# A change to a kernel

A Trainium2 kernel in raw Bass. Each change is traced through the code before it is run; then its result is given, and at the end why.

## The kernel

This version passes the check below. Parts that the changes do not touch are left out, as marked.

~~~python
from contextlib import ExitStack
import concourse.bass as bass
from concourse import mybir
ALU = mybir.AluOpType
ACT = mybir.ActivationFunctionType
AX = mybir.AxisListType
F32 = mybir.dt.float32
BF16 = mybir.dt.bfloat16
I32 = mybir.dt.int32
P = 128
DEBUG = False
def build(nc, t_in, out, dbg=None):
    N, D = t_in["x"].shape
    E = t_in["src"].shape[0]
    HID = t_in["wqkvs"].shape[1]
    LS, LT = t_in["wlr"].shape[0], t_in["wqkvs"].shape[0]
    FF = t_in["w1t"].shape[2]
    HEADS = 8
    DH = HID // HEADS
    VW = DH + 1
    KV = HID + HEADS * VW
    FC = FF // P
    T = -(-N // P)
    NP = T * P
    LAST = N - (T - 1) * P
    DUMMY = NP
    CH = 8
    CH_LOG = 3
    NB = 4
    GMAX = T + E // CH + NB
    EJ = -(-E // P)
    EL = E - (P - 1) * EJ
# ... lines 33 to 38 stand in the diff
        def sb(name, shape, dt=F32):
            return ctx.enter_context(nc.sbuf_tensor(name, shape, dt))
# ... lines 41 to 44 left out
        def dram(name, shape, dt=F32):
            return nc.dram_tensor(name, shape, dt, kind="Internal").ap()
        src_run = dram("src_run", (2 * E + CH,), I32)
# ... lines 48 to 53 left out
        ident = sb("ident", [P, P])
        upper = sb("upper", [P, P])
        iota64_i = sb("iota64_i", [P, 64], I32)
        iota64 = sb("iota64", [P, 64], BF16)
        iota8 = sb("iota8", [P, CH])
# ... lines 59 to 65 stand in the diff
        inv_cnt = sb("inv_cnt", [P, T])
        chunks_f = sb("chunks_f", [32, 4])
# ... lines 68 to 97 left out
        ids = sb("ids", [P, NB, CH], I32)
        xs = pool_a[:, 0:NB * CH * D].rearrange("p (u s d) -> p u s d", u=NB, s=CH)
        kv = pool_a[:, :].rearrange("p (u s d) -> p u s d", u=NB, s=CH)
        xp = pool_b[:, 0:T * D].rearrange("p (t d) -> p t d", d=D)
        kvn = pool_b[:, :].rearrange("p (t d) -> p t d", d=KV)
        x0 = sb("x0", [P, T, D])
# ... lines 104 to 107 left out
        wlr = sb("wlr", [P, LS, D])
        bl_bc = sb("bl_bc", [P, LS, D])
        floors = sb("floors", [P, LS])
        wi = sb("wi", [D, HID])
        wqkvs = sb("wqkvs", [P, LT, 4 * HID])
        w1 = sb("w1", [P, FF])
# ... lines 114 to 124 stand in the diff
        b1 = sb("b1", [P, FC])
        h_all = sb("h_all", [P, T, HID])
        q_all = sb("q_all", [P, T, HID])
        r_all = sb("r_all", [P, T, HID])
        y_all = sb("y_all", [P, T, D])
        q_t = sb("q_t", [P, HID])
        prod = sb("prod", [P, CH, HID])
# ... lines 132 to 165 stand in the diff
        ids_ld = [sem(f"ids_ld{u}") for u in range(NB)]
        rows_ld = [sem(f"rows_ld{u}") for u in range(NB)]
        def base(eng, t):
            return eng.value_load(meta[0:1, bass.ds(t, 1)], min_val=0, max_val=GMAX)
        def chunk_total(eng):
            return eng.value_load(meta[0:1, T:T + 1], min_val=NB, max_val=GMAX)
        def wait_count(eng, semaphore, count):
            eng.wait_ge(semaphore, count)
            eng.sem_inc(S["past_wait"], 1)
        block = ctx.enter_context(nc.Block())
        @block.sync
        def _(sp):
            sp.dma_start(src_run[0:E].rearrange("(a b) -> a b", a=625),
                         t_in["src"].rearrange("(a b) -> a b", a=625)).then_inc(S["src_ld"], 16)
            sp.dma_start(xtab[0:N, :], t_in["x"]).then_inc(S["src_ld"], 16)
            sp.wait_ge(S["dst_free"], 1)
            sp.dma_start(dst_i[0:P - 1, :], t_in["dst"][0:(P - 1) * EJ].rearrange("(p j) -> p j", j=EJ)).then_inc(S["dst_ld"], 16)
            sp.dma_start(dst_i[P - 1:P, 0:EL], t_in["dst"][(P - 1) * EJ:E].rearrange("(p j) -> p j", p=1)).then_inc(S["dst_ld"], 16)
# ... lines 184 to 192 stand in the diff
                sp.dma_start(tile[:, :, :], t_in[name].rearrange("l k n -> k l n")).then_inc(S["w_ld"], 16)
            for layer in range(LT):
                sp.dma_start(w2[:, layer, :, :], t_in["w2t"][layer].rearrange("(c k) n -> k c n", k=P)).then_inc(S["w_ld"], 16)
# ... lines 196 to 204 stand in the diff
            for i, t in enumerate((key_nat, off_nat, deg_nat)):
                sp.dma_start(natural[i, :].rearrange("(a b) -> a b", b=64), t[:, :]).then_inc(S["nat_st"], 16)
# ... lines 207 to 213 left out
            total = chunk_total(sp)
# ... lines 215 to 227 left out
            def feed(first, last):
                with sp.Fori(first, last) as layer:
# ... lines 230 to 232 left out
                    with sp.Fori(0, total, NB) as g:
                        q = layer * total + g
                        k = q // NB
                        for u in range(NB):
                            wait_count(sp, S["chunk_done"], q + (u + 1))
                            sp.dma_start(ids[:, u, :], slot_ids[bass.ds(g + u, 1), :, :].rearrange("a p s -> (a p) s")).then_inc(ids_ld[u], 16)
                            if u >= 2:
                                wait_count(sp, rows_ld[u - 2], 16 * CH * k + 16 * CH)
                                sp.sem_inc(S["gathered"], 1)
                            else:
                                with sp.If(g > 0):
                                    wait_count(sp, rows_ld[u + NB - 2], 16 * CH * k)
                                    sp.sem_inc(S["gathered"], 1)
                    kl = (layer + 1) * total // NB
                    for u in range(NB - 2, NB):
                        wait_count(sp, rows_ld[u], 16 * CH * kl)
                        sp.sem_inc(S["gathered"], 1)
            sp.sem_inc(S["chunk_done"], NB)
# ... lines 251 to 257 stand in the diff
            nc.gpsimd.iota(diff_i[:, :], pattern=[[1, P]], base=0, channel_multiplier=-1).then_inc(S["const_pool"], 1)
            nc.gpsimd.iota(iota64_i[:, :], pattern=[[1, 64]], base=0, channel_multiplier=0).then_inc(S["const_pool"], 1)
            nc.gpsimd.iota(node_i[:, :], pattern=[[P, T]], base=0, channel_multiplier=1).then_inc(S["const_pool"], 1)
            nc.gpsimd.iota(nodekey_i[:, :], pattern=[[-1, 64]], base=4095, channel_multiplier=-64).then_inc(S["const_pool"], 1)
            pool.wait_ge(S["rec_ready"], 1)
            for t in range(T):
                pool.indirect_dma_start(posrec, bass.IndirectOffsetOnAxis(ap=rank_i[:, t:t + 1], axis=0),
# ... lines 265 to 271 stand in the diff
            pool.wait_ge(S["meta_ready"], 1)
            total = chunk_total(pool)
            runs = src_run.rearrange("(n a) -> n a", a=1)
            with pool.Fori(0, total, NB) as g:
# ... lines 276 to 291 left out
            def store(table, rows, ready, stored, count):
                for t in range(T):
                    wait_count(pool, ready, count * T + (t + 1))
                    pool.indirect_dma_start(table, bass.IndirectOffsetOnAxis(ap=posn[:, t, 0:1], axis=0),
                                            rows[:, t, :], None).then_inc(stored, 16)
                wait_count(pool, stored, count * (16 * T) + 16 * T)
# ... lines 298 to 300 left out
            gather(LS - 1, xtab, xs)
            store(kvtab, kvn, S["kv_ready"], S["kv_st"], 0)
            with pool.Fori(LS, LS + LT - 1) as layer:
                gather(layer, kvtab, kv)
# ... lines 305 to 311 stand in the diff
        @block.vector
        def _(dve):
            nc.vector.memset(dst_i, -1).then_inc(S["dst_free"], 1)
            nc.vector.memset(zeros[:, :], 0.0).then_inc(S["const_dve"], 1)
            nc.vector.memset(floors[:, 0:LS - 1], 0.0)
            nc.vector.memset(floors[:, LS - 1:LS], -3.0e38)
# ... lines 318 to 410 left out
            total = chunk_total(dve)
            with dve.Fori(0, LS) as layer:
                with dve.Fori(0, T) as t:
# ... lines 414 to 428 left out
                    nc.vector.tensor_tensor(part[:, :], p_y[:, 0:D], bl_bc[:, bass.ds(layer, 1), :], ALU.add)
                    dve.drain()
                    nc.vector.tensor_scalar(xp[:, bass.ds(t, 1), :], part[:, :], floors[:, bass.ds(layer, 1)], None, ALU.max)
                    dve.drain().then_inc(S["x_ready"], 1)
            dve.drain()
            flat = x0[:, :, :].rearrange("p t d -> p (t d)")
# ... lines 435 to 444 stand in the diff
            nc.vector.reciprocal(rstd[:, :], std[:, :])
            dve.drain()
            for t in range(T):
# ... lines 448 to 591 stand in the diff
            act.sem_inc(S["ids_stored"], NB)
            with act.Fori(0, T) as t:
                act.drain()
                nc.scalar.activation(run_at[:, :], off_pos[:, bass.ds(t, 1)], ACT.Copy)
                with act.Fori(base(act, t), base(act, t + 1)) as g:
                    wait_count(act, S["ids_stored"], g + 1)
                    act.drain()
                    nc.scalar.activation(run_i[:, bass.ds(g % NB, 1), :], run_at[:, :], ACT.Copy).then_inc(S["run_ready"], 1)
                    nc.scalar.activation(run_at[:, :], run_at[:, :], ACT.Copy, bias=float(CH))
            with act.Fori(0, LS) as layer:
                with act.Fori(0, T) as t:
                    n = layer * T + t
                    wait_count(act, S["catt"], n + 1)
                    nc.scalar.copy(catT[:, :], p_t[:, 0:P]).then_inc(S["catc"], 1)
# ... lines 606 to 652 stand in the diff
            pe.wait_ge(S["const_dve"], 2)
            zb = zeros[:, 0:32].bitcast(BF16)
            pe.sem_inc(S["hot_used"], 2)
            nc.tensor.matmul(p_hist[0:64, 0:64], zb, zb, start=True, stop=False)
            with pe.Fori(0, EJ // (2 * JB)) as i:
                for u in range(2):
                    wait_count(pe, S["hot_ready"], 2 * i + (u + 1))
                    for j in range(JB):
                        mm = nc.tensor.matmul(p_hist[0:64, 0:64], hot_hi[u][:, j, :], hot_lo[u][:, j, :], start=False, stop=False)
                    mm.then_inc(S["hot_used"], 1)
# ... lines 663 to 669 left out
            nc.tensor.transpose(p_t[0:T, 0:P], deg_pos[:, :], ident[:, :]).then_inc(S["degT_done"], 1)
            pe.wait_ge(S["cnt_ready"], 1)
            nc.tensor.matmul(p_y[0:1, 0:T + 1], chunks_f[0:T, 1:2], upper[0:T, 0:T + 1], start=True, stop=True).then_inc(S["base_done"], 1)
            pe.wait_ge(S["w_ld"], W_LOADS)
            with pe.Fori(0, LS) as layer:
                with pe.Fori(0, T) as t:
                    n = layer * T + t
                    wait_count(pe, S["catp"], n + 1)
                    nc.tensor.transpose(p_t[:, 0:P], cat[:, :], ident[:, :]).then_inc(S["catt"], 1)
# ... lines 679 to 723 stand in the diff
    from concourse import mybir as mb
    from concourse.bass_utils import run_bass_kernel_spmd as run
    a = {k: np.asarray(v) for k, v in inputs.items()}
    turned = lambda w: np.swapaxes(w, -1, -2)
# ... lines 728 to 741 left out
    arrays, t_in = {}, {}
    for name, v in given.items():
        v = np.ascontiguousarray(v)
        arrays["in_" + name] = v
        t_in[name] = nc.dram_tensor("in_" + name, v.shape, mb.dt.from_np(v.dtype), kind="ExternalInput").ap()
# ... lines 747 to 751 left out
~~~

## The check

Each version is built for the chip and then run in the instruction-level simulator with its race detector on. The run must end, and the outputs must be finite and agree with the reference within bounds. A version can fail by a data race, a semaphore race, a deadlock, NaN or inf, wrong values, a read of memory that it has not written, or a refusal by the build. The simulator fills memory that was never written with NaN and refuses most reads of bytes that still belong to an earlier tile.

## Change 1, to the kernel above

~~~diff
--- before.py
+++ after.py
@@ -33,6 +33,9 @@
     JB = next(j for j in range(32, 0, -1) if EJ % (2 * j) == 0)
     DEG_CLAMP = 4095.0
     NEG = -1.0e30
+    ZW = 512
+    Z_STORES = 16 * (3 + -(-((E + CH) // ZW) // P))
+    G = next(g for g in (5, 4, 3, 2, 1) if T % g == 0)
     W_LOADS = 16 * (2 + LT + 2 + 1 + 6 + 2)
     ctx = ExitStack()
     with ctx:
@@ -59,7 +62,7 @@
         node_i = sb("node_i", [P, T], I32)
         nodekey_i = sb("nodekey_i", [64, 64], I32)
         nodekey = sb("nodekey", [64, 64])
-        zeros = sb("zeros", [P, 1024])
+        zeros = sb("zeros", [P, ZW])
         posn = sb("posn", [P, T, 4], I32)
         deg_pos = sb("deg_pos", [P, T])
         off_pos = sb("off_pos", [P, T])
@@ -114,11 +117,12 @@
         w2 = sb("w2", [P, LT, FC, HID])
         wo = sb("wo", [P, D])
         bi_bc = sb("bi_bc", [P, HID])
-        bqkvs_bc = sb("bqkvs_bc", [P, LT, 4 * HID])
+        ones_row = sb("ones_row", [1, P])
+        bqkvs_row = sb("bqkvs_row", [1, LT, 4 * HID])
+        b2_row = sb("b2_row", [1, LT, HID])
         wbeta_bc = sb("wbeta_bc", [P, LT, 3 * HID])
         lng_bc = sb("lng_bc", [P, LT, HID])
         lnb_bc = sb("lnb_bc", [P, LT, HID])
-        b2_bc = sb("b2_bc", [P, LT, HID])
         bo_bc = sb("bo_bc", [P, D])
         b1_row = sb("b1_row", [LT * FC, P])
         b1_all = sb("b1_all", [P, LT * FC])
@@ -132,34 +136,37 @@
         empty = sb("empty", [P, CH])
         score = sb("score", [P, HEADS, CH + 1])
         top = sb("top", [P, HEADS])
-        delta = sb("delta", [P, HEADS, CH + 1])
-        expo = sb("expo", [P, HEADS, CH + 1])
-        wv = sb("wv", [P, CH + 1, HEADS * VW])
-        acc = sb("acc", [P, HEADS * VW])
-        rden = sb("rden", [P, HEADS])
-        tri = sb("tri", [P, 3 * HID])
-        triw = sb("triw", [P, 3 * HID])
-        gate = sb("gate", [P, 4])
-        y = sb("y", [P, HID])
-        stats = sb("stats", [P, 6])
+        delta = sb("delta", [P, 2, HEADS, CH + 1])
+        expo = sb("expo", [P, 2, HEADS, CH + 1])
+        wv = sb("wv", [P, 2, CH + 1, HEADS * VW])
+        acc = sb("acc", [P, G, HEADS * VW])
+        rden = sb("rden", [P, G, HEADS])
+        tri = sb("tri", [P, G, 3, HID])
+        gate = sb("gate", [P, 4, G])
+        y = sb("y", [P, G, HID])
+        stats = sb("stats", [P, T, 6])
         mv = sb("mv", [P, T, 2])
         std = sb("std", [P, T])
         rstd = sb("rstd", [P, T])
-        h1 = sb("h1", [P, HID])
-        h1T = sb("h1T", [P, P])
-        gT = sb("gT", [P, FC, P])
-        hs = sb("hs", [P, HID])
-        hT = sb("hT", [P, P])
-        xs1 = sb("xs1", [P, D])
-        xT = sb("xT", [D, P])
-        tmp = sb("tmp", [P, HID])
+        h1 = sb("h1", [P, G, HID])
+        hs = sb("hs", [P, G, HID])
+        turned_work = sb("turned_work", [P, 2 * G * P + 2 * FC * P])
+        h1T = turned_work[:, 0:G * P]
+        hT = turned_work[:, G * P:2 * G * P]
+        gT = turned_work[:, 2 * G * P:].rearrange("p (u c k) -> p u c k", u=2, c=FC)
+        triw = turned_work[:, 0:G * 3 * HID].rearrange("p (i f) -> p i f", i=G)
         psum = [ps(f"psum{i}") for i in range(8)]
-        p_hist, p_t, p_y, p_q, p_f1, p_f2, p_t2 = psum[0:7]
+        p_hist, p_t, p_y = psum[0:3]
+        p_turn = psum[0:2]
+        p_wide = psum[2:4]
+        p_f2 = psum[4:6]
+        p_acc = psum[6]
+        p_t2 = psum[7]
         names = """const_pool const_dve dst_free dst_ld src_ld zero_st hot_ready hot_used hist_done
             pre_ready pre_done nat_ready nat_st nat_ld nat_ldb nat_turned rec_ready rec_st pos_ld deg_ready degT_done
             cnt_ready base_done meta_ready run_ready raw_in ids_ready ids_stored xgath xgot
             chunk_done gathered x_ready x_st w_ld w_free catp catt catc mm_done y_free
-            out_ready out_st past_wait ones_ready b1_done b1_used w1_ld kv_ready kv_st d_ready e_done z_ready z_done var_ready std_done h1_ready h1_turned h1T_ready f1_done g_done f2_done hs_ready hs_turned hT_ready proj_done x1_ready x1_turned xT_ready hi_done hi_ready gelu_done fvar_ready fstd_done dbg_s""".split()
+            out_ready out_st past_wait ones_ready b1_done b1_used w1_ld kv_ready kv_st d_ready e_done z_ready z_done var_ready std_done h1_ready h1_turned h1T_ready f1_done g_done f2_done hs_ready hs_turned hT_ready proj_done x1_ready x1_turned xT_ready hi_done hi_ready gelu_done fvar_ready fstd_done h_saved w_ready sum_done acc_saved o_done dbg_s""".split()
         S = {n: sem(n) for n in names}
         raw_ld = [sem(f"raw_ld{u}") for u in range(NB)]
         ids_st = [sem(f"ids_st{u}") for u in range(NB)]
@@ -184,9 +191,11 @@
             sp.wait_ge(S["const_dve"], 1)
             zi = zeros[:, :].bitcast(I32)
             n_tail = E + CH
-            rows = n_tail // 1024
-            sp.dma_start(src_run[E:E + rows * 1024].rearrange("(p j) -> p j", j=1024), zi[0:rows, :]).then_inc(S["zero_st"], 16)
-            sp.dma_start(src_run[E + rows * 1024:2 * E + CH].rearrange("(p j) -> p j", p=1), zi[0:1, 0:n_tail - rows * 1024]).then_inc(S["zero_st"], 16)
+            rows = n_tail // ZW
+            for r in range(0, rows, P):
+                m = min(P, rows - r)
+                sp.dma_start(src_run[E + r * ZW:E + (r + m) * ZW].rearrange("(p j) -> p j", j=ZW), zi[0:m, :]).then_inc(S["zero_st"], 16)
+            sp.dma_start(src_run[E + rows * ZW:2 * E + CH].rearrange("(p j) -> p j", p=1), zi[0:1, 0:n_tail - rows * ZW]).then_inc(S["zero_st"], 16)
             sp.dma_start(xtab[N:NP + 1, :], zeros[0:NP + 1 - N, 0:D]).then_inc(S["zero_st"], 16)
             sp.dma_start(kvtab[DUMMY:DUMMY + 1, :], zeros[0:1, 0:KV]).then_inc(S["zero_st"], 16)
             for tile, name in ((wlr, "wlr"), (wqkvs, "wqkvs")):
@@ -196,9 +205,11 @@
             for tile, name in ((wi, "wi"), (wo, "wo")):
                 sp.dma_start(tile[:, :], t_in[name]).then_inc(S["w_ld"], 16)
             sp.dma_start(b1_row[:, :], t_in["b1"].rearrange("l (c k) -> (l c) k", k=P)).then_inc(S["w_ld"], 16)
-            for tile, name in ((bl_bc, "bl"), (bqkvs_bc, "bqkvs"), (wbeta_bc, "wbeta"), (lng_bc, "lng"), (lnb_bc, "lnb"), (b2_bc, "b2")):
+            for tile, name in ((bl_bc, "bl"), (wbeta_bc, "wbeta"), (lng_bc, "lng"), (lnb_bc, "lnb")):
                 flat = t_in[name].rearrange("(a l) n -> a (l n)", a=1)
                 sp.dma_start(tile[:, :, :].rearrange("p l n -> p (l n)"), flat.partition_broadcast(P)).then_inc(S["w_ld"], 16)
+            for tile, name in ((bqkvs_row, "bqkvs"), (b2_row, "b2")):
+                sp.dma_start(tile[:, :, :], t_in[name].rearrange("(a l) n -> a l n", a=1)).then_inc(S["w_ld"], 16)
             for tile, name in ((bi_bc, "bi"), (bo_bc, "bo")):
                 sp.dma_start(tile[:, :], t_in[name].partition_broadcast(P)).then_inc(S["w_ld"], 16)
             sp.wait_ge(S["nat_ready"], 1)
@@ -251,7 +262,6 @@
             feed(0, LS)
             sp.sem_inc(S["f1_done"], 1)
             feed(LS, LS + LT)
-            sp.wait_ge(S["out_ready"], T)
             sp.wait_ge(S["out_st"], 16 * T)
         @block.gpsimd
         def _(pool):
@@ -265,7 +275,7 @@
                                         rec[:, t, :], None).then_inc(S["rec_st"], 16)
             pool.wait_ge(S["pos_ld"], 16)
             pool.wait_ge(S["src_ld"], 32)
-            pool.wait_ge(S["zero_st"], 64)
+            pool.wait_ge(S["zero_st"], Z_STORES)
             for t in range(T):
                 pool.indirect_dma_start(x0[:, t, :], None, xtab,
                                         bass.IndirectOffsetOnAxis(ap=posn[:, t, 0:1], axis=0)).then_inc(S["xgath"], 16)
@@ -305,7 +315,7 @@
                 scatter(layer, kvtab, kvn, S["kv_ready"], S["kv_st"], layer - (LS - 1))
             gather(LS + LT - 1, kvtab, kv)
             for t in range(T):
-                pool.wait_ge(S["out_ready"], t + 1)
+                pool.wait_ge(S["out_ready"], t // G + 1)
                 m = P if t < T - 1 else LAST
                 pool.indirect_dma_start(out, bass.IndirectOffsetOnAxis(ap=posn[0:m, t, 0:1], axis=0),
                                         y_all[0:m, t, :], None).then_inc(S["out_st"], 16)
@@ -435,10 +445,11 @@
             nc.vector.tensor_tensor(flat, flat, xp.rearrange("p t d -> p (t d)"), ALU.add)
             dve.drain()
             for t in range(T):
-                nc.vector.bn_stats(stats[:, :], x0[:, t, :])
-                dve.drain()
-                nc.vector.bn_aggr(mv[:, t, :], stats[:, :])
-                dve.drain()
+                nc.vector.bn_stats(stats[:, t, :], x0[:, t, :])
+            dve.drain()
+            for t in range(T):
+                nc.vector.bn_aggr(mv[:, t, :], stats[:, t, :])
+            dve.drain()
             nc.vector.tensor_scalar(std[:, :], mv[:, :, 1], 1e-5, None, ALU.add)
             dve.drain().then_inc(S["var_ready"], 1)
             dve.wait_ge(S["std_done"], 1)
@@ -448,144 +459,150 @@
                 nc.vector.tensor_scalar(x0[:, t, :], x0[:, t, :], mv[:, t, 0:1], rstd[:, t:t + 1], ALU.subtract, ALU.mult)
             dve.drain()
             nc.vector.memset(kvn[:, :, :], 1.0)
+            nc.vector.memset(ones_row[:, :], 1.0)
+            dve.drain().then_inc(S["ones_ready"], 1)
             dve.wait_ge(S["b1_done"], 1)
-            nc.vector.tensor_copy(b1_all[:, :], p_t2[:, 0:LT * FC]).then_inc(S["b1_used"], 1)
-            def project(t, layer, n):
-                def add(dst, c, src=None):
-                    bias = bqkvs_bc[:, bass.ds(layer, 1), c * HID:(c + 1) * HID]
-                    return nc.vector.tensor_tensor(dst, p_q[:, c * HID:(c + 1) * HID], bias, ALU.add)
-                wait_count(dve, S["proj_done"], n + 1)
-                add(tmp[:, :], 0)
-                add(kvn[:, bass.ds(t, 1), 0:HID], 1)
-                vals = kvn[:, bass.ds(t, 1), HID:KV].rearrange("p a (h w) -> p (a h) w", w=VW)[:, :, 0:DH]
-                nc.vector.tensor_tensor(vals, p_q[:, 2 * HID:3 * HID].rearrange("p (h w) -> p h w", w=DH),
-                                        bqkvs_bc[:, bass.ds(layer, 1), 2 * HID:3 * HID].rearrange("p a (h w) -> p (a h) w", w=DH), ALU.add)
-                add(r_all[:, bass.ds(t, 1), :], 3)
-                dve.drain()
-                nc.vector.tensor_scalar(q_all[:, bass.ds(t, 1), :], tmp[:, :], float(DH) ** -0.5, None, ALU.mult)
-                dve.drain().then_inc(S["kv_ready"], 1)
-            with dve.Fori(0, T) as t:
-                dve.drain()
-                nc.vector.tensor_copy(xs1[:, :], x0[:, bass.ds(t, 1), :]).then_inc(S["x1_ready"], 1)
-                wait_count(dve, S["hi_done"], t + 1)
-                nc.vector.tensor_tensor(y[:, :], p_y[:, 0:HID], bi_bc[:, :], ALU.add).then_inc(S["hi_ready"], 1)
-                wait_count(dve, S["gelu_done"], t + 1)
-                nc.vector.tensor_copy(h_all[:, bass.ds(t, 1), :], hs[:, :])
-                project(t, 0, t)
-            def attend(t, layer):
-                dve.drain()
-                nc.vector.tensor_copy(q_t[:, :], q_all[:, bass.ds(t, 1), :])
-                nc.vector.memset(score[:, :, CH], NEG)
-                nc.vector.memset(acc[:, :], 0.0)
-                with dve.Fori(base(dve, t), base(dve, t + 1)) as g:
-                    q = (layer + LS) * total + g
-                    ql = layer * total + g
-                    u = g % NB
-                    wait_count(dve, S["gathered"], q + 1)
+            nc.vector.tensor_copy(b1_all[:, :], p_t2[:, 0:LT * FC])
+            dve.drain().then_inc(S["b1_used"], 1)
+            with dve.Fori(0, T // G) as j:
+                nc.vector.tensor_copy(y[:, :, 0:D], x0[:, bass.ds(j * G, G), :])
+                dve.drain().then_inc(S["x1_ready"], 1)
+                for i in range(G):
+                    wait_count(dve, S["hi_done"], j * G + (i + 1))
+                    nc.vector.tensor_tensor(h1[:, i, :], p_f2[i // 4][:, i % 4 * P:(i % 4 + 1) * P], bi_bc[:, :], ALU.add)
+                dve.drain().then_inc(S["hi_ready"], 1)
+                wait_count(dve, S["hs_ready"], j + 1)
+                nc.vector.tensor_copy(h_all[:, bass.ds(j * G, G), :], hs[:, :, :])
+                dve.drain().then_inc(S["h_saved"], 1)
+            def scores(g, ql, layer):
+                u = g % NB
+                wait_count(dve, S["gathered"], LS * total + ql + 1)
+                dve.drain()
+                nc.vector.tensor_tensor(prod[:, :, :], kv[:, bass.ds(u, 1), :, 0:HID].rearrange("p u s d -> p (u s) d"),
+                                        q_t[:, :].unsqueeze(1).to_broadcast((P, CH, HID)), ALU.mult)
+                nc.vector.tensor_scalar(empty[:, :], ids[:, bass.ds(u, 1), :], float(DUMMY), NEG, ALU.is_equal, ALU.mult)
+                dve.drain()
+                nc.vector.tensor_reduce(score[:, :, 0:CH].rearrange("p h s -> p s h"),
+                                        prod[:, :, :].rearrange("p s (h d) -> p s h d", d=DH), AX.X, ALU.add)
+                dve.drain()
+                nc.vector.tensor_tensor(score[:, :, 0:CH], score[:, :, 0:CH],
+                                        empty[:, :].unsqueeze(1).to_broadcast((P, HEADS, CH)), ALU.add)
+                dve.drain()
+                nc.vector.tensor_reduce(top[:, :], score[:, :, :], AX.X, ALU.max)
+                dve.drain()
+                nc.vector.tensor_tensor(delta[:, bass.ds(g % 2, 1), :, :].rearrange("p a h s -> p (a h) s"), score[:, :, :],
+                                        top[:, :].unsqueeze(2).to_broadcast((P, HEADS, CH + 1)), ALU.subtract).then_inc(S["d_ready"], 1)
+                dve.drain()
+                nc.vector.tensor_copy(score[:, :, CH], top[:, :])
+            def weigh(g, ql):
+                u, v = g % NB, g % 2
+                wait_count(dve, S["e_done"], ql + 1)
+                nc.vector.tensor_tensor(wv[:, bass.ds(v, 1), 0:CH, :].rearrange("p a s (h w) -> p (a s) h w", w=VW),
+                                        kv[:, bass.ds(u, 1), :, HID:KV].rearrange("p u s (h w) -> p (u s) h w", w=VW),
+                                        expo[:, bass.ds(v, 1), :, 0:CH].rearrange("p a h s -> p (a s) h").unsqueeze(3).to_broadcast((P, CH, HEADS, VW)),
+                                        ALU.mult).then_inc(S["chunk_done"], 1)
+                wait_count(dve, S["sum_done"], ql + 1)
+                nc.vector.tensor_tensor(wv[:, bass.ds(v, 1), CH, :].rearrange("p a (h w) -> p (a h) w", w=VW),
+                                        p_acc[:, 0:HEADS * VW].rearrange("p (h w) -> p h w", w=VW),
+                                        expo[:, bass.ds(v, 1), :, CH:CH + 1].rearrange("p a h s -> p (a h) s").to_broadcast((P, HEADS, VW)),
+                                        ALU.mult).then_inc(S["w_ready"], 1)
+            def attend(j, layer):
+                first = base(dve, j * G)
+                with dve.Fori(j * G, j * G + G) as t:
                     dve.drain()
-                    nc.vector.tensor_tensor(prod[:, :, :], kv[:, bass.ds(u, 1), :, 0:HID].rearrange("p u s d -> p (u s) d"),
-                                            q_t[:, :].unsqueeze(1).to_broadcast((P, CH, HID)), ALU.mult)
-                    nc.vector.tensor_scalar(empty[:, :], ids[:, bass.ds(u, 1), :], float(DUMMY), NEG, ALU.is_equal, ALU.mult)
-                    dve.drain()
-                    nc.vector.tensor_reduce(score[:, :, 0:CH].rearrange("p h s -> p s h"),
-                                            prod[:, :, :].rearrange("p s (h d) -> p s h d", d=DH), AX.X, ALU.add)
-                    dve.drain()
-                    nc.vector.tensor_tensor(score[:, :, 0:CH], score[:, :, 0:CH],
-                                            empty[:, :].unsqueeze(1).to_broadcast((P, HEADS, CH)), ALU.add)
-                    dve.drain()
-                    nc.vector.tensor_reduce(top[:, :], score[:, :, :], AX.X, ALU.max)
-                    dve.drain()
-                    nc.vector.tensor_tensor(delta[:, :, :], score[:, :, :],
-                                            top[:, :].unsqueeze(2).to_broadcast((P, HEADS, CH + 1)), ALU.subtract).then_inc(S["d_ready"], 1)
-                    wait_count(dve, S["e_done"], ql + 1)
-                    nc.vector.tensor_copy(score[:, :, CH], top[:, :])
-                    nc.vector.tensor_tensor(wv[:, 0:CH, :].rearrange("p s (h w) -> p s h w", w=VW),
-                                            kv[:, bass.ds(u, 1), :, HID:KV].rearrange("p u s (h w) -> p (u s) h w", w=VW),
-                                            expo[:, :, 0:CH].rearrange("p h s -> p s h").unsqueeze(3).to_broadcast((P, CH, HEADS, VW)),
-                                            ALU.mult).then_inc(S["chunk_done"], 1)
-                    nc.vector.tensor_tensor(wv[:, CH, :].rearrange("p (h w) -> p h w", w=VW),
-                                            acc[:, :].rearrange("p (h w) -> p h w", w=VW),
-                                            expo[:, :, CH:CH + 1].to_broadcast((P, HEADS, VW)), ALU.mult)
-                    dve.drain()
-                    nc.vector.tensor_reduce(acc[:, :], wv[:, :, :].rearrange("p s f -> p f s"), AX.X, ALU.add)
-                dve.drain()
-            def finish(t, layer, n):
-                accw = acc[:, :].rearrange("p (h w) -> p h w", w=VW)
-                nc.vector.tensor_scalar(rden[:, :], accw[:, :, DH], 1e-16, None, ALU.add)
-                nc.vector.tensor_copy(tri[:, HID:2 * HID], r_all[:, bass.ds(t, 1), :])
-                dve.drain()
-                nc.vector.reciprocal(rden[:, :], rden[:, :])
-                dve.drain()
-                nc.vector.tensor_tensor(tri[:, 0:HID].rearrange("p (h w) -> p h w", w=DH), accw[:, :, 0:DH],
-                                        rden[:, :].unsqueeze(2).to_broadcast((P, HEADS, DH)), ALU.mult)
-                dve.drain()
-                nc.vector.tensor_tensor(tri[:, 2 * HID:3 * HID], tri[:, 0:HID], tri[:, HID:2 * HID], ALU.subtract)
-                dve.drain()
-                nc.vector.tensor_tensor(triw[:, :], tri[:, :], wbeta_bc[:, bass.ds(layer, 1), :], ALU.mult)
-                dve.drain()
-                nc.vector.tensor_reduce(gate[:, 0:1], triw[:, :], AX.X, ALU.add)
+                    nc.vector.tensor_copy(q_t[:, :], q_all[:, bass.ds(t, 1), :])
+                    nc.vector.memset(score[:, :, CH], 2 * NEG)
+                    with dve.Fori(base(dve, t), base(dve, t + 1)) as g:
+                        ql = layer * total + g
+                        scores(g, ql, layer)
+                        with dve.If(g > first):
+                            weigh(g + (2 * NB - 1), ql - 1)
+                last = base(dve, j * G + G)
+                weigh(last + (2 * NB - 1), layer * total + last - 1)
+            def gate_and_norm(j, layer, m):
+                ts = bass.ds(j * G, G)
+                wait_count(dve, S["acc_saved"], m * G + (G + 1))
+                accw = acc[:, :, :].rearrange("p i (h w) -> p i h w", w=VW)
+                nc.vector.tensor_scalar(rden[:, :, :], accw[:, :, :, DH], 1e-16, None, ALU.add)
+                nc.vector.tensor_copy(tri[:, :, 1, :], r_all[:, ts, :])
+                dve.drain()
+                nc.vector.reciprocal(rden[:, :, :], rden[:, :, :])
+                dve.drain()
+                for i in range(G):
+                    nc.vector.tensor_tensor(tri[:, i, 0, :].rearrange("p (h w) -> p h w", w=DH), accw[:, i, :, 0:DH],
+                                            rden[:, i, :].unsqueeze(2).to_broadcast((P, HEADS, DH)), ALU.mult)
+                dve.drain()
+                nc.vector.tensor_tensor(tri[:, :, 2, :], tri[:, :, 0, :], tri[:, :, 1, :], ALU.subtract)
+                nc.vector.tensor_tensor(y[:, :, :], tri[:, :, 0, :], h_all[:, ts, :], ALU.add)
+                dve.drain()
+                nc.vector.tensor_tensor(triw[:, :, :], tri[:, :, :, :].rearrange("p i c f -> p i (c f)"),
+                                        wbeta_bc[:, bass.ds(layer, 1), :].to_broadcast((P, G, 3 * HID)), ALU.mult)
+                dve.drain()
+                nc.vector.tensor_reduce(gate[:, 0, :], triw[:, :, :], AX.X, ALU.add)
                 dve.drain().then_inc(S["z_ready"], 1)
-                wait_count(dve, S["z_done"], n + 1)
-                nc.vector.tensor_scalar(gate[:, 2:3], gate[:, 1:2], 1.0, None, ALU.add)
-                dve.drain()
-                nc.vector.reciprocal(gate[:, 2:3], gate[:, 2:3])
-                dve.drain()
-                nc.vector.tensor_scalar(gate[:, 3:4], gate[:, 2:3], -1.0, None, ALU.mult)
-                dve.drain()
-                nc.vector.scalar_tensor_tensor(out=y[:, :], in0=tri[:, 2 * HID:3 * HID], scalar=gate[:, 3:4], in1=tri[:, 0:HID],
-                                               op0=ALU.mult, op1=ALU.add)
-                dve.drain()
-                nc.vector.tensor_tensor(y[:, :], y[:, :], h_all[:, bass.ds(t, 1), :], ALU.add)
-                dve.drain()
-                norm(y, n + 1)
-                nc.vector.tensor_scalar(tmp[:, :], y[:, :], mv[:, 0, 0:1], rstd[:, 0:1], ALU.subtract, ALU.mult)
-                dve.drain()
-                nc.vector.tensor_tensor(tmp[:, :], tmp[:, :], lng_bc[:, bass.ds(layer, 1), :], ALU.mult)
-                dve.drain()
-                nc.vector.tensor_tensor(h1[:, :], tmp[:, :], lnb_bc[:, bass.ds(layer, 1), :], ALU.add)
+                wait_count(dve, S["z_done"], m + 1)
+                nc.vector.tensor_scalar(gate[:, 2, :], gate[:, 1, :], -1.0, -1.0, ALU.mult, ALU.add)
+                dve.drain()
+                nc.vector.reciprocal(gate[:, 3, :], gate[:, 2, :])
+                dve.drain()
+                for i in range(G):
+                    nc.vector.scalar_tensor_tensor(out=y[:, i, :], in0=tri[:, i, 2, :], scalar=gate[:, 3, i:i + 1], in1=y[:, i, :],
+                                                   op0=ALU.mult, op1=ALU.add)
+                dve.drain()
+                for i in range(G):
+                    nc.vector.bn_stats(stats[:, i, :], y[:, i, :])
+                dve.drain()
+                for i in range(G):
+                    nc.vector.bn_aggr(mv[:, i, :], stats[:, i, :])
+                dve.drain()
+                nc.vector.tensor_scalar(std[:, 0:G], mv[:, 0:G, 1], 1e-5, None, ALU.add)
+                dve.drain().then_inc(S["var_ready"], 1)
+                wait_count(dve, S["std_done"], m + 2)
+                nc.vector.reciprocal(rstd[:, 0:G], std[:, 0:G])
+                dve.drain()
+                for i in range(G):
+                    nc.vector.tensor_scalar(y[:, i, :], y[:, i, :], mv[:, i, 0:1], rstd[:, i:i + 1], ALU.subtract, ALU.mult)
+                dve.drain()
+                nc.vector.tensor_tensor(y[:, :, :], y[:, :, :], lng_bc[:, bass.ds(layer, 1), :].to_broadcast((P, G, HID)), ALU.mult)
+                dve.drain()
+                nc.vector.tensor_tensor(h1[:, :, :], y[:, :, :], lnb_bc[:, bass.ds(layer, 1), :].to_broadcast((P, G, HID)), ALU.add)
                 dve.drain().then_inc(S["h1_ready"], 1)
-                wait_count(dve, S["f2_done"], n + 1)
-                nc.vector.tensor_tensor(tmp[:, :], p_f2[:, 0:HID], b2_bc[:, bass.ds(layer, 1), :], ALU.add)
-                dve.drain()
-                nc.vector.tensor_tensor(hs[:, :], tmp[:, :], h1[:, :], ALU.add)
+            def new_states(j, m):
+                for i in range(G):
+                    wait_count(dve, S["f2_done"], m * G + (i + 1))
+                    nc.vector.tensor_tensor(hs[:, i, :], p_f2[i // 4][:, i % 4 * P:(i % 4 + 1) * P], h1[:, i, :], ALU.add)
                 dve.drain().then_inc(S["hs_ready"], 1)
-            def norm(v, count):
-                nc.vector.bn_stats(stats[:, :], v[:, :])
-                dve.drain()
-                nc.vector.bn_aggr(mv[:, 0, :], stats[:, :])
-                dve.drain()
-                nc.vector.tensor_scalar(std[:, 0:1], mv[:, 0, 1:2], 1e-5, None, ALU.add)
-                dve.drain().then_inc(S["var_ready"], 1)
-                wait_count(dve, S["std_done"], count + 1)
-                nc.vector.reciprocal(rstd[:, 0:1], std[:, 0:1])
-                dve.drain()
-            with dve.Fori(0, LT - 1) as layer:
-                with dve.Fori(0, T) as t:
-                    n = layer * T + t
-                    attend(t, layer)
-                    finish(t, layer, n)
-                    nc.vector.tensor_copy(h_all[:, bass.ds(t, 1), :], hs[:, :])
-                    project(t, layer + 1, n + T)
-            with dve.Fori(0, T) as t:
-                n = (LT - 1) * T + t
-                attend(t, LT - 1)
-                finish(t, LT - 1, n)
-                wait_count(dve, S["proj_done"], n + T + 1)
-                nc.vector.tensor_tensor(xs1[:, :], p_q[:, 0:D], bo_bc[:, :], ALU.add)
-                dve.drain()
-                nc.vector.tensor_tensor(xs1[:, :], xs1[:, :], x0[:, bass.ds(t, 1), :], ALU.add)
-                dve.drain()
-                nc.vector.bn_stats(stats[:, :], xs1[:, :])
-                dve.drain()
-                nc.vector.bn_aggr(mv[:, 0, :], stats[:, :])
-                dve.drain()
-                nc.vector.tensor_scalar(std[:, 0:1], mv[:, 0, 1:2], 1e-5, None, ALU.add)
+                nc.vector.tensor_copy(h_all[:, bass.ds(j * G, G), :], hs[:, :, :])
+                dve.drain().then_inc(S["h_saved"], 1)
+            def output(j):
+                for i in range(G):
+                    wait_count(dve, S["o_done"], j * G + (i + 1))
+                    nc.vector.tensor_tensor(y[:, i, 0:D], p_f2[i // 4][:, i % 4 * P:i % 4 * P + D], bo_bc[:, :], ALU.add)
+                dve.drain()
+                nc.vector.tensor_tensor(y[:, :, 0:D], y[:, :, 0:D], x0[:, bass.ds(j * G, G), :], ALU.add)
+                dve.drain()
+                for i in range(G):
+                    nc.vector.bn_stats(stats[:, i, :], y[:, i, 0:D])
+                dve.drain()
+                for i in range(G):
+                    nc.vector.bn_aggr(mv[:, i, :], stats[:, i, :])
+                dve.drain()
+                nc.vector.tensor_scalar(std[:, 0:G], mv[:, 0:G, 1], 1e-5, None, ALU.add)
                 dve.drain().then_inc(S["fvar_ready"], 1)
-                wait_count(dve, S["fstd_done"], t + 1)
-                nc.vector.reciprocal(rstd[:, 0:1], std[:, 0:1])
-                dve.drain()
-                nc.vector.tensor_scalar(y_all[:, bass.ds(t, 1), :], xs1[:, :], mv[:, 0, 0:1], rstd[:, 0:1], ALU.subtract, ALU.mult)
+                wait_count(dve, S["fstd_done"], j + 1)
+                nc.vector.reciprocal(rstd[:, 0:G], std[:, 0:G])
+                dve.drain()
+                for i in range(G):
+                    nc.vector.tensor_scalar(y_all[:, bass.ds(j * G + i, 1), :], y[:, i, 0:D], mv[:, i, 0:1], rstd[:, i:i + 1], ALU.subtract, ALU.mult)
                 dve.drain().then_inc(S["out_ready"], 1)
+            with dve.Fori(0, LT) as layer:
+                with dve.Fori(0, T // G) as j:
+                    m = layer * (T // G) + j
+                    attend(j, layer)
+                    gate_and_norm(j, layer, m)
+                    new_states(j, m)
+                    with dve.If(layer == LT - 1):
+                        output(j)
         @block.scalar
         def _(act):
             act.wait_ge(S["meta_ready"], 1)
@@ -606,47 +623,67 @@
             act.wait_ge(S["var_ready"], 1)
             nc.scalar.activation(std[:, :], std[:, :], ACT.Sqrt)
             act.drain().then_inc(S["std_done"], 1)
-            def copy_state(n):
-                wait_count(act, S["hs_turned"], n + 1)
-                nc.scalar.copy(hT[:, :], p_t[:, 0:P])
-                act.drain().then_inc(S["hT_ready"], 1)
-            with act.Fori(0, T) as t:
-                wait_count(act, S["x1_turned"], t + 1)
-                nc.scalar.copy(xT[:, :], p_t[0:D, 0:P]).then_inc(S["xT_ready"], 1)
-                wait_count(act, S["hi_ready"], t + 1)
-                nc.scalar.activation(hs[:, :], y[:, :], ACT.Gelu)
-                act.drain()
-                act.sem_inc(S["gelu_done"], 1)
-                act.sem_inc(S["hs_ready"], 1)
-                copy_state(t)
+            def turned(src, dst, name_in, name_out, m):
+                for i in range(G):
+                    wait_count(act, S[name_in], m * G + (i + 1))
+                    nc.scalar.copy(dst[:, i * P:(i + 1) * P], src[i % 2][:, 0:P]).then_inc(S[name_out], 1)
+            def projections(j, n0):
+                for i in range(G):
+                    wait_count(act, S["proj_done"], n0 + (i + 1))
+                    ts = bass.ds(j * G + i, 1)
+                    p = p_wide[i % 2]
+                    nc.scalar.activation(q_all[:, ts, :], p[:, 0:HID], ACT.Copy, scale=float(DH) ** -0.5)
+                    nc.scalar.activation(kvn[:, ts, 0:HID], p[:, HID:2 * HID], ACT.Copy)
+                    nc.scalar.activation(kvn[:, ts, HID:KV].rearrange("p a (h w) -> p (a h) w", w=VW)[:, :, 0:DH],
+                                         p[:, 2 * HID:3 * HID].rearrange("p (h w) -> p h w", w=DH), ACT.Copy)
+                    nc.scalar.activation(r_all[:, ts, :], p[:, 3 * HID:4 * HID], ACT.Copy)
+                    act.drain().then_inc(S["kv_ready"], 1)
+            with act.Fori(0, T // G) as j:
+                for i in range(G):
+                    wait_count(act, S["x1_turned"], j * G + (i + 1))
+                    nc.scalar.copy(h1T[0:D, i * P:(i + 1) * P], p_turn[i % 2][0:D, 0:P]).then_inc(S["xT_ready"], 1)
+                wait_count(act, S["hi_ready"], j + 1)
+                nc.scalar.activation(hs[:, :, :], h1[:, :, :], ACT.Gelu)
+                act.drain().then_inc(S["hs_ready"], 1)
+                turned(p_turn, hT, "hs_turned", "hT_ready", j)
+                projections(j, j * G)
             act.wait_ge(S["b1_used"], 1)
             total = chunk_total(act)
             with act.Fori(0, LT) as layer:
                 act.drain()
                 nc.scalar.copy(b1[:, :], b1_all[:, bass.ds(layer * FC, FC)])
-                with act.Fori(0, T) as t:
-                    n = layer * T + t
-                    with act.Fori(base(act, t), base(act, t + 1)) as g:
-                        wait_count(act, S["d_ready"], layer * total + g + 1)
-                        nc.scalar.activation(expo[:, :, :], delta[:, :, :], ACT.Exp)
-                        act.drain().then_inc(S["e_done"], 1)
-                    wait_count(act, S["z_ready"], n + 1)
-                    nc.scalar.activation(gate[:, 1:2], gate[:, 0:1], ACT.Exp, scale=-1.0)
+                with act.Fori(0, T // G) as j:
+                    m = layer * (T // G) + j
+                    for i in range(G):
+                        t = j * G + i
+                        with act.Fori(base(act, t), base(act, t + 1)) as g:
+                            wait_count(act, S["d_ready"], layer * total + g + 1)
+                            v = bass.ds(g % 2, 1)
+                            nc.scalar.activation(expo[:, v, :, :].rearrange("p a h s -> p (a h s)"),
+                                                 delta[:, v, :, :].rearrange("p a h s -> p (a h s)"), ACT.Exp)
+                            act.drain().then_inc(S["e_done"], 1)
+                        wait_count(act, S["sum_done"], layer * total + base(act, t + 1) + 1)
+                        nc.scalar.copy(acc[:, i, :], p_acc[:, 0:HEADS * VW]).then_inc(S["acc_saved"], 1)
+                    wait_count(act, S["z_ready"], m + 1)
+                    nc.scalar.activation(gate[:, 1, :], gate[:, 0, :], ACT.Exp, scale=-1.0)
                     act.drain().then_inc(S["z_done"], 1)
-                    wait_count(act, S["var_ready"], n + 2)
-                    nc.scalar.activation(std[:, 0:1], std[:, 0:1], ACT.Sqrt)
+                    wait_count(act, S["var_ready"], m + 2)
+                    nc.scalar.activation(std[:, 0:G], std[:, 0:G], ACT.Sqrt)
                     act.drain().then_inc(S["std_done"], 1)
-                    wait_count(act, S["h1_turned"], n + 1)
-                    nc.scalar.copy(h1T[:, :], p_t2[:, 0:P])
-                    act.drain().then_inc(S["h1T_ready"], 1)
-                    wait_count(act, S["f1_done"], n + 2)
-                    for c in range(FC):
-                        nc.scalar.activation(gT[:, c, :], p_f1[:, c * P:(c + 1) * P], ACT.Gelu, bias=b1[:, c:c + 1])
-                    act.drain().then_inc(S["g_done"], 1)
-                    copy_state(n + T)
-                    with act.If(layer == LT - 1):
-                        wait_count(act, S["fvar_ready"], t + 1)
-                        nc.scalar.activation(std[:, 0:1], std[:, 0:1], ACT.Sqrt)
+                    turned(p_turn, h1T, "h1_turned", "h1T_ready", m)
+                    for i in range(G):
+                        wait_count(act, S["f1_done"], m * G + (i + 2))
+                        if i >= 2:
+                            wait_count(act, S["f2_done"], m * G + (i - 1))
+                        for c in range(FC):
+                            nc.scalar.activation(gT[:, i % 2, c, :], p_wide[i % 2][:, c * P:(c + 1) * P], ACT.Gelu, bias=b1[:, c:c + 1])
+                        act.drain().then_inc(S["g_done"], 1)
+                    turned(p_turn, hT, "hs_turned", "hT_ready", m + T // G)
+                    with act.If(layer < LT - 1):
+                        projections(j, m * G + T)
+                    with act.Else():
+                        wait_count(act, S["fvar_ready"], j + 1)
+                        nc.scalar.activation(std[:, 0:G], std[:, 0:G], ACT.Sqrt)
                         act.drain().then_inc(S["fstd_done"], 1)
         @block.tensor
         def _(pe):
@@ -679,45 +716,70 @@
                     wait_count(pe, S["catc"], n + 1)
                     nc.tensor.matmul(p_y[:, 0:D], catT[:, :], wlr[:, bass.ds(layer, 1), :], start=True, stop=True).then_inc(S["mm_done"], 1)
             nc.tensor.transpose(p_t2[:, 0:LT * FC], b1_row[:, :], ident[0:LT * FC, 0:LT * FC]).then_inc(S["b1_done"], 1)
-            def state_out(layer, n):
-                wait_count(pe, S["hs_ready"], n + 1)
-                nc.tensor.transpose(p_t[:, 0:P], hs[:, :], ident[:, :]).then_inc(S["hs_turned"], 1)
-                wait_count(pe, S["hT_ready"], n + 1)
-                nc.tensor.matmul(p_q[:, :], hT[:, :], wqkvs[:, bass.ds(layer, 1), :], start=True, stop=True).then_inc(S["proj_done"], 1)
-            with pe.Fori(0, T) as t:
-                wait_count(pe, S["x1_ready"], t + 1)
-                nc.tensor.transpose(p_t[0:D, 0:P], xs1[:, :], ident[:, :]).then_inc(S["x1_turned"], 1)
-                wait_count(pe, S["xT_ready"], t + 1)
-                nc.tensor.matmul(p_y[:, 0:HID], xT[:, :], wi[:, :], start=True, stop=True).then_inc(S["hi_done"], 1)
-                state_out(0, t)
-            def feed_forward(n):
-                wait_count(pe, S["h1_ready"], n + 1)
-                nc.tensor.transpose(p_t2[:, 0:P], h1[:, :], ident[:, :]).then_inc(S["h1_turned"], 1)
-                wait_count(pe, S["h1T_ready"], n + 1)
+            pe.wait_ge(S["ones_ready"], 1)
+            pe.sem_inc(S["acc_saved"], 1)
+            nc.tensor.matmul(p_acc[:, 0:HEADS * VW], ident[:, :], zeros[:, 0:HEADS * VW], start=True, stop=True).then_inc(S["sum_done"], 1)
+            def turn(states, name_in, name_out, copied, m, rows=P):
+                wait_count(pe, S[name_in], m + 1)
+                for i in range(G):
+                    if i >= 2:
+                        wait_count(pe, S[copied], m * G + (i - 1))
+                    nc.tensor.transpose(p_turn[i % 2][0:rows, 0:P], states[:, i, 0:rows], ident[:, :]).then_inc(S[name_out], 1)
+            def project(layer, m):
+                turn(hs, "hs_ready", "hs_turned", "hT_ready", m)
+                for i in range(G):
+                    wait_count(pe, S["hT_ready"], m * G + (i + 1))
+                    if i >= 2:
+                        wait_count(pe, S["kv_ready"], m * G + (i - 1))
+                    nc.tensor.matmul(p_wide[i % 2][:, :], ones_row[:, :], bqkvs_row[:, bass.ds(layer, 1), :], start=True, stop=False)
+                    nc.tensor.matmul(p_wide[i % 2][:, :], hT[:, i * P:(i + 1) * P], wqkvs[:, bass.ds(layer, 1), :],
+                                     start=False, stop=True).then_inc(S["proj_done"], 1)
+            def column(i, width):
+                return p_f2[i // 4][:, i % 4 * P:i % 4 * P + width]
+            with pe.Fori(0, T // G) as j:
+                turn(y, "x1_ready", "x1_turned", "xT_ready", j, rows=D)
+                for i in range(G):
+                    wait_count(pe, S["xT_ready"], j * G + (i + 1))
+                    nc.tensor.matmul(column(i, HID), h1T[0:D, i * P:(i + 1) * P], wi[:, :], start=True, stop=True).then_inc(S["hi_done"], 1)
+                project(0, j)
+            def outer(i, layer, m):
+                wait_count(pe, S["g_done"], m * G + (i + 1))
+                nc.tensor.matmul(column(i, HID), ones_row[:, :], b2_row[:, bass.ds(layer, 1), :], start=True, stop=False)
                 for c in range(FC):
-                    mm = nc.tensor.matmul(p_f1[:, c * P:(c + 1) * P], w1[:, c * P:(c + 1) * P], h1T[:, :], start=True, stop=True)
-                mm.then_inc(S["f1_done"], 1)
-                wait_count(pe, S["g_done"], n + 1)
-            def feed_forward_out(layer):
-                for c in range(FC):
-                    mm = nc.tensor.matmul(p_f2[:, 0:HID], gT[:, c, :], w2[:, bass.ds(layer, 1), c, :], start=(c == 0), stop=(c == FC - 1))
+                    mm = nc.tensor.matmul(column(i, HID), gT[:, i % 2, c, :], w2[:, bass.ds(layer, 1), c, :], start=False, stop=(c == FC - 1))
                 mm.then_inc(S["f2_done"], 1)
-            with pe.Fori(0, LT - 1) as layer:
+            total = chunk_total(pe)
+            with pe.Fori(0, LT) as layer:
                 wait_count(pe, S["w1_ld"], 16 * layer + 16)
-                with pe.Fori(0, T) as t:
-                    n = layer * T + t
-                    feed_forward(n)
-                    feed_forward_out(layer)
-                    state_out(layer + 1, n + T)
-            pe.wait_ge(S["w1_ld"], 16 * LT)
-            with pe.Fori(0, T) as t:
-                n = (LT - 1) * T + t
-                feed_forward(n)
-                feed_forward_out(LT - 1)
-                wait_count(pe, S["hs_ready"], n + T + 1)
-                nc.tensor.transpose(p_t[:, 0:P], hs[:, :], ident[:, :]).then_inc(S["hs_turned"], 1)
-                wait_count(pe, S["hT_ready"], n + T + 1)
-                nc.tensor.matmul(p_q[:, 0:D], hT[:, :], wo[:, :], start=True, stop=True).then_inc(S["proj_done"], 1)
+                with pe.Fori(0, T // G) as j:
+                    m = layer * (T // G) + j
+                    with pe.Fori(j * G, j * G + G) as t:
+                        wait_count(pe, S["acc_saved"], layer * T + t + 1)
+                        with pe.Fori(base(pe, t), base(pe, t + 1)) as g:
+                            wait_count(pe, S["w_ready"], layer * total + g + 1)
+                            for s in range(CH + 1):
+                                mm = nc.tensor.matmul(p_acc[:, 0:HEADS * VW], ident[:, :], wv[:, bass.ds(g % 2, 1), s, :],
+                                                      start=(s == 0), stop=(s == CH))
+                            mm.then_inc(S["sum_done"], 1)
+                    turn(h1, "h1_ready", "h1_turned", "h1T_ready", m)
+                    for i in range(G):
+                        if i >= 2:
+                            wait_count(pe, S["g_done"], m * G + (i - 1))
+                        wait_count(pe, S["h1T_ready"], m * G + (i + 1))
+                        for c in range(FC):
+                            mm = nc.tensor.matmul(p_wide[i % 2][:, c * P:(c + 1) * P], w1[:, c * P:(c + 1) * P], h1T[:, i * P:(i + 1) * P],
+                                                  start=True, stop=True)
+                        mm.then_inc(S["f1_done"], 1)
+                        if i:
+                            outer(i - 1, layer, m)
+                    outer(G - 1, layer, m)
+                    with pe.If(layer < LT - 1):
+                        project((layer + 1).with_bounds(min_val=1, max_val=LT - 1), m + T // G)
+                    with pe.Else():
+                        turn(hs, "hs_ready", "hs_turned", "hT_ready", m + T // G)
+                        for i in range(G):
+                            wait_count(pe, S["hT_ready"], (m + T // G) * G + (i + 1))
+                            nc.tensor.matmul(column(i, D), hT[:, i * P:(i + 1) * P], wo[:, :], start=True, stop=True).then_inc(S["o_done"], 1)
 def kernel(**inputs):
     import numpy as np
     import concourse.bacc as bacc
~~~

### Trace

1. The hunks in order.
- Constants: `ZW = 512`, `Z_STORES`, and `G`, the largest of 5..1 dividing T.
- Buffers: `zeros` shrinks to 512 columns. `bqkvs_row`, `b2_row` and `ones_row` replace broadcast tiles. Work tiles gain a G dimension, `delta`, `expo` and `wv` gain two slots, and `turned_work` holds h1T, hT, gT and triw.
- PSUM: `p_hist, p_t, p_y` = banks 0-2, `p_turn` = 0-1, `p_wide` = 2-3, `p_f2` = 4-5, `p_acc` = 6, `p_t2` = 7.
- SP: zero stores loop, row loads, `out_ready` wait dropped. Pool: `Z_STORES`, `t // G + 1`.
- DVE, ACT, PE: attention pipelined, summation moved to PE, projections evacuated by ACT.

2. Zero stores. `Z_STORES = 16 * (3 + ceil(((E+CH)//ZW)/P))`. The loop issues ceil(rows/P) stores, plus the tail, xtab and kvtab: three more. The counts agree. The tail reads `zi[0:1, 0:n_tail - rows*ZW]`, under 512 columns. The kvtab store needs KV <= 512: the one-bank output `p_wide[:, :]` puts HID at 128 (4*HID = 512), so KV = 128+8*17 = 264. It fits.

3. `W_LOADS = 16*(2+LT+2+1+6+2)`. Issued: 2, LT, 2, 1, then 4+2, then 2. It agrees. `ones_row` is written by DVE and drained into `ones_ready`, and PE has `pe.wait_ge(S["ones_ready"], 1)` before its use. Does the omitted code also increment `ones_ready`? The name is in the old list with no printed use, so that cannot be settled here.

4. G. T is not printed. G <= 5 and PSUM column i needs i//4 in {0,1}: `p_f2` has two banks, enough. triw needs G*3*HID = 384G columns inside 256G+2*FC*128. With FC from `p_f1` of 512 columns: FC <= 4. G=5, FC=4: 1920 against 2304. G=5, FC=2: 1920 against 1792, which would not hold the slice. FF is unprinted; a one-bank `p_wide` fits FC=4, and FF = 4*HID = 512 would be natural.

5. Aliasing of triw over h1T, hT, gT. DVE writes triw in `gate_and_norm(j)`, after waiting `acc_saved` at m*G+G+1. The prior group's readers: h1T read by f1 matmuls, hT by projections or, in the last layer, by the `wo` matmuls, gT by `outer`. DVE had waited all `f2_done` of the prior group in `new_states`, covering h1T and gT. hT is read by PE in `project` of group m-1, or in the last layer by its `wo` matmuls, after DVE's hs_ready. After a group below the last layer, the `acc_saved` copy by ACT comes after ACT's `projections(j, ...)`, which waited `proj_done` for all G tiles; after one in the last layer, DVE itself waited `o_done` for all G tiles in `output`. So hT's readers are done. For triw read completion against ACT writing h1T: ACT waits `h1_turned`, which follows `h1_ready`, after the reduce was drained. Closed.

6. First-group h1T use. Opening loop: ACT writes h1T[0:D] for j+1 after `x1_turned`, while hi matmuls of j finished before `hi_ready`. ACT waited `hi_ready` j. Closed. First `attend` triw against opening hT: ACT order through `proj_done` again covers it.

7. h1 in the opening loop: DVE writes h1 for j+1 after `hi_done` at (j+1)*G+1. ACT's Gelu of j read h1; DVE waited `hs_ready` j+1. Closed. y: the copy for j+1 overwrites y read by transposes of j; `hi_done` for all i of j follows `x1_turned` through ACT. Closed. hs: Gelu of j+1 overwrites hs read by DVE's `h_all` copy and by the transposes of j. The transposes were waited in `turned(... "hs_turned")`. For DVE's copy: ACT waits `hi_ready` j+2, incremented by DVE after draining the copy. Closed.

8. hs in the main loop. `new_states` on DVE writes hs for m after `f2_done`. Readers of the previous hs are transposes `hs_turned` and DVE's own copy into `h_all`, which was drained; f2 follows the transposes in PE order, and completions are in order as the Trainium skill states for matmuls. ACT's path also covers them. Closed.

9. PSUM p_turn, banks 0-1. `turn` writes i, waiting `copied` at m*G+i-1 for i>=2; this means copy i-2 done. For i = 0, 1 the previous users are the last copies of the prior turn. `turn(hs)` after x1: PE waited `xT_ready` for all G. After `turn(h1)`: `h1T_ready` all. After `project`: `hT_ready` all. Closed. p_t in the LS loop: `catc` waited. p_hist is bank 0, consumed earlier.

10. p_wide = banks 2-3, and p_y = bank 2. The last LS matmul into p_y is read by DVE before `x_ready`; `project` comes after x1_ready. Closed. `project`: i>=2 waits `kv_ready` at m*G+i-1. For i = 0, 1, the previous use is the last group's projections or f1 tiles. f1 then project: ACT's Gelu reads `g_done` waited in `outer` for all i. Closed. Project m then f1 of a later group: f1 starts after `h1T_ready`, which ACT gives after its earlier `projections`. Project 0 of j+1 in the opening loop: `hT_ready` of j+1 comes after ACT's projections of j. Closed.

11. `kv_ready` counts. Opening: T increments; each layer but the last: T more. Project index passed `m + T // G`, so counts (m+T/G)*G+... and `projections(j, m*G+T)` agree. Pool's `store` waits `ready, count*T + t+1`, fine. Is kvn overwritten by ACT while Pool's scatter of the previous layer still reads it? `store` ends by waiting `stored`; gather then follows, and DVE's attention needs gathered rows, and every later ACT projection comes after attention of that layer. The order runs through SP's `gathered`. Closed as before. kvn ones memset by DVE precedes `ones_ready`; ACT's first kvn write comes after `proj_done`, which PE issues after `ones_ready`. Closed. q_all, r_all: DVE reads q_all in attend j for layer+1; ordering ACT write → DVE read passes through kv_ready → Pool store → gather → `gathered`? q_t is copied in `attend` *before* the first `scores` waits `gathered`.

12. That last place: at layer L+1, j=0, DVE runs `nc.vector.tensor_copy(q_t[:, :], q_all[:, bass.ds(t, 1), :])` after the previous `new_states`, with no wait on `kv_ready`. For j=0, t=0..G-1 the q_all rows were written by ACT in group j=0 of layer L. If T//G > 1, DVE has since waited `acc_saved` of group j=1, which ACT did after draining `projections(0)`. So rows of group 0 are covered. The last group's rows, j = T/G-1, are read at layer L+1 after DVE waited `gathered` for chunks of earlier groups, and `z_done` of group 0. Covered. If T//G == 1, the rows are the last projected and the race is real.

13. The same at layer 0: opening j = T/G-1 ends with DVE's copy of hs, then `attend(0, 0)` reads q_all rows 0..G-1. With T/G >= 2, ACT's projections of j=0 precede `hs_ready` of j=1, waited by DVE. Closed. T is sized for an r32 graph; E is divisible by 625 and the 64-chunk key layout with `chunks_f` of 32 partitions bounds T+1 <= 32. N of several thousand rows is likely, giving T/G >= 2; T cannot be formed from the printed lines.

14. `r_all` and `h_all`: r_all is read after `acc_saved`, later than ACT's earlier groups. r_all write in layer L group j comes after DVE's tri copy of that group, as z_ready precedes. q_all write for group j comes after DVE's attend of j. Closed.

15. Attention pipeline. `weigh(g + 7, ql - 1)`: u = (g+7)%4 = (g-1)%4, v = (g+7)%2 = (g-1)%2. Correct. delta slot v at g is rewritten when Exp of g-2 has finished: `weigh(g-2)` ran in trip g-1 with the e_done wait. expo slot g is written by ACT after `d_ready` g; DVE's reads of slot g-2 in weigh(g-2) precede d_ready g in DVE order. But the last read and d_ready sit with several drains between. Closed. wv slot v at chunk g-1 was read by PE for g-3: DVE waited `sum_done` ql+1 with ql = g-2 in the previous weigh, i.e. value g-1.

16. Sum values. The initial matmul gives sum_done 1. Chunk q completes to q+2. `weigh` for ql waits ql+1: chunk ql-1 done. PE waits `w_ready` ql+1. ACT waits total*layer + base(t+1) + 1: last chunk of t done. At a new t, score's CH column is 2*NEG, so expo of the carried slot is exp(2*NEG - top) = 0 unless top is NEG itself: top = -1e30 gives -1e30, also 0. Carried finite p_acc times 0 is zero. Closed.

17. p_acc bank 6 conflicts. DVE reads p_acc in weigh, while ACT may read p_acc for `acc[:, i, :]` of tile t at the same moment: both are released by the same `sum_done` value. At t's last chunk q, ACT waits q+2; DVE's weigh(q+1), run in tile t+1's second trip or at its close, waits (q+1)+1 = q+2. Both engines then read bank 6, same quadrants, unordered. The PSUM page says a ScalarE read with a VectorE read on one bank × quadrant raises `PSUM_COLLISION`, reads against reads included. Does anything order them? DVE's weigh(q+1) waits `e_done` q+2 first. ACT issues Exp of q+1 after `nc.scalar.copy(acc[:, i, :] ...)` in program order, because the copy closes tile i before tile i+1's loop. e_done is attached to a drain after that Exp, so the copy is complete. This orders copy before DVE's read. Across groups, `gate_and_norm` waits acc_saved. Closed.

18. PE rewriting p_acc: waits `acc_saved` layer*T+t+1. PE's own `sem_inc` gives 1, then ACT one per tile: value before tile n is n+1. DVE waits m*G+G+1. Correct. PE's write of chunk q+1 waits `w_ready`, after DVE's read. Closed. A PE-side `sem_inc(S["acc_saved"], 1)` mixes with ACT increments, but ACT's first needs `sum_done` from work PE issues later, so it is ordered.

19. acc and the gate: ACT rewrites acc[:, i] for the next group while DVE may still read accw? ACT waited `z_ready` of the previous group, after those reads drained. Closed. `base(act, t + 1) + 1` is a register expression, as elsewhere.

20. p_f2 banks 4-5: four columns of a bank carry separate groups. `outer(i)` with start=True on column i clears the bank's bits, but column i-1 has already stopped. Between, DVE reads column i-1 in `new_states` as soon as `f2_done` i arrives, while PE's `outer(i)` writes the same bank 4. `wait_count(dve, S["f2_done"], m * G + (i + 1))` then reads `p_f2[i // 4][:, i % 4 * P:...]`: with i=0, DVE reads bank 4 after f2_done of tile 0, and PE goes on to f1 of 2 and `outer(1)` into bank 4, waiting for ACT's `g_done` and `h1T_ready`, not DVE. The PSUM page names this a collision at disjoint columns too: TensorE write against VectorE read on one bank × quadrant. The opening loop has it as well: `hi_done` i=0 releases DVE's read of bank 4 while PE's next `matmul(column(1, HID))` writes bank 4, held only by `xT_ready`. `output` repeats it.

21. Does any line hold those apart? In the opening loop PE for i=1 waits `xT_ready` j*G+2 from ACT, which does not depend on DVE. Nothing does. If G were 1, each group would be separate; but T with no divisor in 2..5 is unlikely. So the accesses to bank 4 by two engines are unordered, and a bank conflict check falls on the first of them.

22. Forecast. The trip counts, aliases and p_acc handshakes hold. The fault met first is in the opening loop, bank 4: DVE reads column 0 while PE may write column 1. It counts as a race if the detector works by bank; if it worked by bytes only, the columns are disjoint and the version would go through. The possible q_all race with T//G == 1 and unprinted FC ranks behind.

Verdict before the run: it fails with a data race (chance of passing: 42 in 100).

### Result

The version failed with a data race.

~~~text
PsumBankConflict: PSUM bank conflict (core 0): DVE READ(psum4) and the earlier PE WRITE(psum4) both use PSUM bank 4, partitions 0-31, and nothing orders them: the earlier instruction is PE instruction #975 and engine DVE is only synchronized with PE instructions through #972.
Prior Instruction I-3768 :  PE Matmult out=[dt.float32@psum4_set+384:[[512, 128], [1, 128]]] in=[dt.float32@wi_set:[[128, 64], [1, 128]], dt.float32@turned_work_set+384:[[2304, 64], [1, 128]]] start_tensor_calc=True stop_tensor_calc=True tile_size=(64, 128) tile_position=(0, 0)  update:S[hi_done]++1
Current Instruction I-2193 : DVE TensorTensor out=[dt.float32@h1_set:[[640, 128], [1, 128]]] in=[dt.float32@psum4_set:[[512, 128], [1, 128]], dt.float32@bi_bc_set:[[128, 128], [1, 128]]] op=AluOpType.add 
~~~

## Trying a fix

Step 20 found this: DVE's add (I-2193) reads `psum4` while PE's `hi_done` matmul (I-3768, instruction #975) writes column 3, output `+384`; DVE is synchronized only through #972. Reads must follow the whole group's writes; `new_states` and `output` need the same.

~~~diff
--- before.py
+++ after.py
@@ -468,6 +468,6 @@
                 nc.vector.tensor_copy(y[:, :, 0:D], x0[:, bass.ds(j * G, G), :])
                 dve.drain().then_inc(S["x1_ready"], 1)
-                for i in range(G):
-                    wait_count(dve, S["hi_done"], j * G + (i + 1))
+                wait_count(dve, S["hi_done"], j * G + G)
+                for i in range(G):
                     nc.vector.tensor_tensor(h1[:, i, :], p_f2[i // 4][:, i % 4 * P:(i % 4 + 1) * P], bi_bc[:, :], ALU.add)
                 dve.drain().then_inc(S["hi_ready"], 1)
@@ -569,6 +569,6 @@
                 dve.drain().then_inc(S["h1_ready"], 1)
             def new_states(j, m):
-                for i in range(G):
-                    wait_count(dve, S["f2_done"], m * G + (i + 1))
+                wait_count(dve, S["f2_done"], m * G + G)
+                for i in range(G):
                     nc.vector.tensor_tensor(hs[:, i, :], p_f2[i // 4][:, i % 4 * P:(i % 4 + 1) * P], h1[:, i, :], ALU.add)
                 dve.drain().then_inc(S["hs_ready"], 1)
@@ -576,6 +576,6 @@
                 dve.drain().then_inc(S["h_saved"], 1)
             def output(j):
-                for i in range(G):
-                    wait_count(dve, S["o_done"], j * G + (i + 1))
+                wait_count(dve, S["o_done"], j * G + G)
+                for i in range(G):
                     nc.vector.tensor_tensor(y[:, i, 0:D], p_f2[i // 4][:, i % 4 * P:i % 4 * P + D], bo_bc[:, :], ALU.add)
                 dve.drain()
~~~

PE finishes all G columns without needing DVE's evacuation, so the later waits cannot deadlock. The next writes to banks 4 and 5 follow `x1_ready`, `h1_ready` or `hs_ready`, each after DVE's drained reads. Counts stay exact and no space is added. The remaining risk is a second fault that this early stop hid, in the `p_acc` handshake, the two slots of `wv` or the numerics of the rewritten gate. Chance of passing: 72 in 100.

The patched version passed the check.

The run confirms the wait in the opening loop and shows no second fault; the patch was not run on a chip. It cures the fault. The hunks in `new_states` and `output` follow from the same code, but no run tested them alone. The patch gives up DVE's adds beside PE's later columns. The try's "Reads must follow the whole group's writes" asks for more than the rule does: it also holds bank 4's reads for column 4, which lies in bank 5. The packed columns stay.

## Why change 1 failed

The PSUM page decides the case: two engines on one bank and quadrant need an order between them, even at disjoint columns. Before the change each tile had `p_y` and `p_f2` to itself, and PE's next write waited for `x1_ready` or `h1_ready`, which DVE gave after its read. On a chip an overlap raises `PSUM_COLLISION`, and the colliding read mostly returns wrong data. No chip run is shown.

The trace in hindsight. Step 20 decided it, and step 21 found no line that orders the pair.

Step 13 gives a false reason in "bounds T+1 <= 32": `chunks_f[0:T, 1:2]` on 32 partitions bounds only T at 32. The number itself holds, since the G = 5 found below must divide T.

Step 17 is inexact in "tile t+1's second trip or at its close": the closing `weigh` runs once per group. If tile t+1 has one chunk and does not end the group, its chunk is weighed in the next tile's first trip. The order through `e_done` stays the same.

The result settles that the detector works by bank, which step 22 left open. It also gives G = 5, from the `h1_set` row of 640 = 5 × 128, and FC = 4, from the `turned_work` row of 2304 = 1280 + 256 × 4. So step 4's slice holds its 1920 columns.

Step 12's `q_all` doubt needs T//G = 1. The patched version keeps those lines and no race was reported, so T//G is likely at least 2. Steps 3, 11 and 13 rested partly on left-out lines or a guess about N.

To carry over. When a change packs several matmul outputs into one PSUM bank and another engine drains them one by one, check that every read is ordered against every write to the same bank and quadrant, because disjoint columns still conflict. The first read can wait for the last write to that bank, as here, or each later write can wait for the read before it.
